# A change to a kernel

A Trainium2 kernel in raw Bass. Each change is traced through the code before it is run; then its result is given, and at the end why.

## The inputs

The reference program's inputs, by name, type and shape:

~~~text
x: float32 [32, 32, 256]
itok_B_0_7: int32 [32]
fside_8xS_0: float32 [8, 32]
L0_cond_weights: float32 [8, 32, 32]
L0_ffn_gate_w: float32 [256, 768]
L0_ffn_up_w: float32 [256, 768]
L0_ffn_down_w: float32 [768, 256]
L0_ffn_gate_scale: float32 [768]
L0_ffn_up_scale: float32 [768]
L0_ffn_down_scale: float32 [256]
~~~

## The kernel

This version passes the check below.

~~~python
from contextlib import ExitStack
import concourse.bass as bass
from concourse import mybir
ALU = mybir.AluOpType
ACT = mybir.ActivationFunctionType
BF16 = mybir.dt.bfloat16
F32 = mybir.dt.float32
F32R = mybir.dt.float32r
I32 = mybir.dt.int32
U32 = mybir.dt.uint32
P = 128
def adaln_ffn(
    nc: bass.Bass,
    x: bass.AP,
    subjects: bass.AP,
    consts: bass.AP,
    weights: bass.AP,
    down_scale: bass.AP,
    out: bass.AP,
):
    B, C, T = out.shape
    D = C
    N = 8
    J = P // C
    G = B // J
    KC = T // P
    IC = weights.shape[0]
    HALVES = 2
    TOK = B * D // HALVES
    GH = G // HALVES
    GU = 2 * KC * P
    WCOL = GU + T
    STEPS = IC * HALVES
    LAG = 2
    SLOTS = 4
    BITS = 3
    PAIRS = N // 2
    LAST = 2
    LO_ROW = 32
    WARM = (8, 2, 1, 1)
    STEP = [(i, n) for i in range(IC - 3) for n in range(HALVES)] + [(i, n) for n in range(HALVES)
                                                                     for i in range(IC - 3, IC)]
    HALF_DONE = [max(s for s, (_, m) in enumerate(STEP) if m == n) for n in range(HALVES)]
    assert TOK == 512 and B * C == G * P and weights.shape[2] == WCOL
    EXPONENT = 0x7F800000
    LEAST = 2.0 ** -6
    BELOW = 1.0 - 2.0 ** -15
    SHIFT = 2.0 ** (23 - 3)
    BIAS = N * D
    SCALES = BIAS + D
    CONSTS = SCALES + 2 * IC
    FLAT = G
    out_rows = out.rearrange("(g j) c t -> (j c) g t", j=J)
    with ExitStack() as ctx:
        def sb(name, shape, dt=F32):
            return ctx.enter_context(nc.sbuf_tensor(name, shape, dt))
        def ps(name, shape):
            return ctx.enter_context(nc.psum_tensor(name, shape, F32))
        def sem(name):
            return ctx.enter_context(nc.semaphore(name))
        x_sb = sb("x_sb", [P, G, T])
        subj_i = sb("subj_i", [P, G + B], I32)
        const_in = sb("const_in", [P, CONSTS])
        cond_rep = const_in[:, 0:BIAS].rearrange("p (q e d) -> p q e d", e=2, d=D)
        bias_in = const_in[:, BIAS:BIAS + D]
        scale_col = const_in[:, SCALES:CONSTS]
        down_sc = sb("down_sc", [P, T])
        w_in = sb("w_in", [P, IC, WCOL])
        w_big = sb("w_big", [P, IC, WCOL])
        w_q = sb("w_q", [P, IC, WCOL], F32R)
        bit_of = sb("bit_of", [P, BITS], I32)
        iota_p = sb("iota_p", [P, 1])
        big_least = sb("big_least", [P, 1])
        warm = sb("warm", [P, P], BF16)
        ones_f = sb("ones_f", [P, P])
        ones_r = sb("ones_r", [P, P], F32R)
        pick_b = sb("pick_b", [P, B])
        cond_bd = sb("cond_bd", [P, G, P])
        bits_sb = sb("bits_sb", [P, BITS - 1, G], I32)
        bias_r = sb("bias_r", [P, D], F32R)
        bias_tok = sb("bias_tok", [P, B, D], F32R)
        h_hi = sb("h_hi", [P, HALVES, KC, TOK], F32R)
        h_lo = sb("h_lo", [P, HALVES, KC, TOK], F32R)
        silu = sb("silu", [P, 2, TOK])
        fuse_last = sb("fuse_last", [P, TOK])
        f_hi = sb("f_hi", [P, SLOTS, TOK], F32R)
        f_lo = sb("f_lo", [P, SLOTS, TOK], F32R)
        y_sc = sb("y_sc", [P, G, T])
        res = sb("res", [P, G, T])
        acc = ps("acc", [P, 4, 512])
        gu = ps("gu", [P, 2, 2, 512])
        gu_flat = gu.rearrange("p s w c -> p (s w c)")
        warm_ps = gu[:, 0, 0]
        tree = [gu_flat[:, at:at + 512].rearrange("p (q g d) -> p q g d", g=GH, d=D) for at in (512 + 256, 3 * 512)]
        bits = [acc[:, 3, 0:G].bitcast(I32), bits_sb[:, 0], bits_sb[:, 1]]
        subj_in = sem("subj_in")
        const_ld = sem("const_ld")
        down_sc_ld = sem("down_sc_ld")
        x_ld = [sem(f"x_ld{n}") for n in range(HALVES)]
        w_ld = [sem(f"w_ld{i}") for i in range(IC)]
        warm_set = sem("warm_set")
        iota_made = sem("iota_made")
        ones_set = sem("ones_set")
        least_set = sem("least_set")
        bit_set = sem("bit_set")
        bd_zeroed = sem("bd_zeroed")
        bits_made = sem("bits_made")
        bias_pick_made = sem("bias_pick_made")
        tree_even = [sem(f"tree_even{n}") for n in range(HALVES)]
        tree_level = [sem(f"tree_level{n}") for n in range(HALVES)]
        cond_placed = [sem(f"cond_placed{n}") for n in range(HALVES)]
        bias_hi_made = sem("bias_hi_made")
        bias_lo_made = sem("bias_lo_made")
        bias_placed = sem("bias_placed")
        ones_made = sem("ones_made")
        h_made = sem("h_made")
        h_hi_made = sem("h_hi_made")
        h_lo_made = sem("h_lo_made")
        quant_power = sem("quant_power")
        quant_big = sem("quant_big")
        sum_dve = sem("sum_dve")
        sum_pool = sem("sum_pool")
        quant_dve = sem("quant_dve")
        quant_pool = sem("quant_pool")
        gate_made = sem("gate_made")
        up_made = sem("up_made")
        silu_made = sem("silu_made")
        fuse_made = sem("fuse_made")
        f_hi_made = sem("f_hi_made")
        f_lo_made = sem("f_lo_made")
        down_made = sem("down_made")
        y_made = sem("y_made")
        y_scaled = sem("y_scaled")
        res_dve = sem("res_dve")
        res_pool = sem("res_pool")
        stored = sem("stored")
        block = ctx.enter_context(nc.Block())
        GATE = KC * P
        BIGS = ((0, 0, GU), (1, 0, WCOL), (0, GU, WCOL)) + tuple((i, 0, WCOL) for i in range(2, IC))
        DVE_PIECES = ((0, 0, GATE), (0, GU, WCOL), (2, 0, WCOL), (1, GU, WCOL))
        POOL_PIECES = ((0, GATE, GU), (1, 0, GU)) + tuple((i, 0, WCOL) for i in range(3, IC))
        def big_count(i, lo):
            return 1 + [b for b, (t, l, h) in enumerate(BIGS) if t == i and l <= lo < h][0]
        def wait_quant(eng, i, lo):
            for pieces, done in ((DVE_PIECES, quant_dve), (POOL_PIECES, quant_pool)):
                for e, (t, l, h) in enumerate(pieces):
                    if t == i and l <= lo < h:
                        eng.wait_ge(done, e + 1)
        def fused(s):
            return fuse_last if s == STEPS - 1 else gu[:, s % 2, 1]
        @block.sync
        def _(sp):
            def load_x(n):
                sp.dma_start(x_sb[:, n * GH:(n + 1) * GH], x[n]).then_inc(x_ld[n], 16)
            def load_w(i):
                sp.dma_start(w_in[:, i], weights[i]).then_inc(w_ld[i], 16)
            sp.dma_start(const_in[:], consts).then_inc(const_ld, 16)
            load_x(0)
            load_w(1)
            load_x(1)
            for i in range(2, IC):
                load_w(i)
            sp.dma_start(down_sc[:], down_scale.partition_broadcast(P)).then_inc(down_sc_ld, 16)
            for m0, m1, pool_tiles, dve_tiles in ((0, 2, 1, 1), (2, 4, 2, 2), (4, 5, 3, 2), (5, 7, 4, 3), (7, 8, 4, 4)):
                sp.wait_ge(res_pool, pool_tiles)
                sp.wait_ge(res_dve, dve_tiles)
                sp.dma_start(out_rows[:, m0:m1], res[:, m0:m1]).then_inc(stored, 16)
            sp.wait_ge(stored, 16 * 5)
        @block.scalar
        def _(act):
            act.dma_start(subj_i[:], subjects).then_inc(subj_in, 16)
            act.dma_start(w_in[:, 0], weights[0]).then_inc(w_ld[0], 16)
            def big(b):
                i, lo, hi = BIGS[b]
                act.wait_ge(quant_power, 1 + max(i, 0 if b == 0 else 1))
                nc.scalar.activation(w_big[:, i, lo:hi], w_big[:, i, lo:hi], ACT.Relu, bias=big_least[:],
                                     scale=BELOW * SHIFT).then_inc(quant_big, 1)
            nc.scalar.preload_act_table(ACT.Silu)
            act.wait_ge(const_ld, 16)
            nc.scalar.copy(tree[0][:, 2:PAIRS], cond_rep[:, 2:PAIRS, 0].unsqueeze(2).to_broadcast([P, 2, GH, D])
                           ).then_inc(tree_even[0], 1)
            nc.scalar.copy(tree[1], cond_rep[:, :, 0].unsqueeze(2).to_broadcast([P, PAIRS, GH, D])
                           ).then_inc(tree_even[1], 1)
            def place(n):
                groups = slice(n * GH, (n + 1) * GH)
                act.wait_ge(tree_level[n], BITS)
                for j in range(0, 2):
                    rows = slice(j * C, (j + 1) * C)
                    nc.scalar.copy(cond_bd[rows, groups, j * D:(j + 1) * D],
                                   tree[n][rows, 0]).then_inc(cond_placed[n], 1)
            def high_of_h(n, k):
                act.wait_ge(h_made, KC * n + k + 1)
                nc.scalar.copy(h_hi[:, n, k], acc[:, KC * n + k]).then_inc(h_hi_made, 1)
            act.wait_ge(bd_zeroed, 1)
            act.wait_ge(least_set, 1)
            place(0)
            big(0)
            high_of_h(0, 0)
            big(1)
            place(1)
            high_of_h(0, 1)
            big(2)
            high_of_h(1, 0)
            high_of_h(1, 1)
            def silu_of(s):
                act.wait_ge(gate_made, s + 1)
                if s >= 2:
                    act.wait_ge(fuse_made, s - 1)
                i = STEP[s][0]
                nc.scalar.activation(silu[:, s % 2], gu[:, s % 2, 0], ACT.Silu,
                                     scale=scale_col[:, i:i + 1]).then_inc(silu_made, 1)
            def round_of(s, cols, count):
                act.wait_ge(fuse_made, count)
                if s >= SLOTS:
                    act.wait_ge(down_made, s - SLOTS + 1)
                nc.scalar.copy(f_hi[:, s % SLOTS, cols], fused(s)[:, cols]).then_inc(f_hi_made, 1)
            for s in range(STEPS):
                silu_of(s)
                if s < 2:
                    big(s + 3)
                elif s in (3, 4):
                    big(s + 2)
                if s < STEPS - 1:
                    round_of(s, slice(0, TOK), s + 1)
            for q in range(LAST):
                round_of(STEPS - 1, slice(q * TOK // LAST, (q + 1) * TOK // LAST), STEPS + q)
        @block.gpsimd
        def _(pool):
            nc.gpsimd.iota(iota_p[:], [[0, 1]], base=0, channel_multiplier=1,
                           allow_small_or_imprecise_dtypes=True).then_inc(iota_made, 1)
            pool.wait_ge(iota_made, 1)
            nc.gpsimd.iota(iota_p[LO_ROW:2 * LO_ROW], [[0, 1]], base=0, channel_multiplier=1,
                           allow_small_or_imprecise_dtypes=True).then_inc(iota_made, 1)
            pool.wait_ge(iota_made, 2)
            pool.wait_ge(const_ld, 16)
            nc.gpsimd.tensor_copy(bias_r[:], bias_in).then_inc(bias_hi_made, 1)
            pool.wait_ge(bias_hi_made, 1)
            nc.gpsimd.tensor_tensor(bias_r[LO_ROW:2 * LO_ROW], bias_in[LO_ROW:2 * LO_ROW],
                                    bias_r[LO_ROW:2 * LO_ROW].bitcast(F32), ALU.subtract).then_inc(bias_lo_made, 1)
            pool.wait_ge(bias_pick_made, 1)
            pool.wait_ge(bias_lo_made, 1)
            for n in range(HALVES):
                batches = slice(n * TOK // D, (n + 1) * TOK // D)
                shape = [P, TOK // D, D]
                nc.gpsimd.tensor_tensor(bias_tok[:, batches], pick_b[:, batches].unsqueeze(2).to_broadcast(shape),
                                        bias_r[:].bitcast(F32).unsqueeze(1).to_broadcast(shape),
                                        ALU.mult).then_inc(bias_placed, 1)
            for e, (i, lo, hi) in enumerate(POOL_PIECES):
                pool.wait_ge(quant_big, big_count(i, lo))
                nc.gpsimd.tensor_tensor(w_in[:, i, lo:hi], w_in[:, i, lo:hi], w_big[:, i, lo:hi],
                                        ALU.add).then_inc(sum_pool, 1)
                pool.wait_ge(sum_pool, e + 1)
                nc.gpsimd.tensor_tensor(w_q[:, i, lo:hi], w_in[:, i, lo:hi], w_big[:, i, lo:hi],
                                        ALU.subtract).then_inc(quant_pool, 1)
            for m, scaled in ((1, 1), (2, 2), (4, 3), (5, 4)):
                pool.wait_ge(x_ld[m // GH], 16)
                pool.wait_ge(y_scaled, scaled)
                nc.gpsimd.tensor_tensor(res[:, m], y_sc[:, m], x_sb[:, m], ALU.add).then_inc(res_pool, 1)
        @block.vector
        def _(dve):
            def power(i, lo=0, hi=WCOL):
                dve.wait_ge(w_ld[i], 16)
                nc.vector.tensor_scalar(w_big[:, i, lo:hi].bitcast(U32), w_in[:, i, lo:hi].bitcast(U32), EXPONENT,
                                        0, ALU.bitwise_and, ALU.bitwise_or).then_inc(quant_power, 1)
            def add_big(e):
                i, lo, hi = DVE_PIECES[e]
                dve.wait_ge(quant_big, big_count(i, lo))
                nc.vector.tensor_tensor(w_in[:, i, lo:hi], w_in[:, i, lo:hi], w_big[:, i, lo:hi],
                                        ALU.add).then_inc(sum_dve, 1)
            def take_big(e):
                i, lo, hi = DVE_PIECES[e]
                dve.wait_ge(sum_dve, e + 1)
                nc.vector.tensor_tensor(w_q[:, i, lo:hi], w_in[:, i, lo:hi], w_big[:, i, lo:hi],
                                        ALU.subtract).then_inc(quant_dve, 1)
            nc.vector.memset(warm[:].bitcast(U32), 0).then_inc(warm_set, 1)
            nc.vector.memset(ones_f[:], 1.0).then_inc(ones_set, 1)
            nc.vector.memset(big_least[:], LEAST * SHIFT).then_inc(least_set, 1)
            for k in range(BITS):
                nc.vector.memset(bit_of[:, k:k + 1], 1 << k).then_inc(bit_set, 1)
            nc.vector.memset(cond_bd[:], 0.0).then_inc(bd_zeroed, 1)
            dve.wait_ge(ones_set, 1)
            nc.vector.tensor_copy(ones_r[:], ones_f[:]).then_inc(ones_made, 1)
            dve.wait_ge(subj_in, 16)
            dve.wait_ge(bit_set, BITS)
            nc.vector.tensor_tensor(bits[0], subj_i[:, 0:G], bit_of[:, 0:1].to_broadcast([P, G]),
                                    ALU.bitwise_and).then_inc(bits_made, 1)
            nc.vector.tensor_tensor(bits_sb[:], subj_i[:, 0:G].unsqueeze(1).to_broadcast([P, BITS - 1, G]),
                                    bit_of[:, 1:BITS].unsqueeze(2).to_broadcast([P, BITS - 1, G]),
                                    ALU.bitwise_and).then_inc(bits_made, 1)
            dve.wait_ge(iota_made, 2)
            nc.vector.tensor_tensor(pick_b[:], subj_i[:, FLAT:FLAT + B], iota_p[:].to_broadcast([P, B]),
                                    ALU.is_equal).then_inc(bias_pick_made, 1)
            def select(n):
                groups = slice(n * GH, (n + 1) * GH)
                for k in range(BITS):
                    left = PAIRS >> k
                    if k == 0:
                        dve.wait_ge(tree_even[n], 2 - n)
                        to = tree[n]
                        data = cond_rep[:, :, 1].unsqueeze(2).to_broadcast([P, PAIRS, GH, D])
                    else:
                        dve.wait_ge(tree_level[n], k)
                        step = 1 << (k - 1)
                        to = tree[n][:, 0:PAIRS:2 * step]
                        data = tree[n][:, step:PAIRS:2 * step]
                    mask = bits[k][:, groups].unsqueeze(1).unsqueeze(3).to_broadcast([P, left, GH, D])
                    nc.vector.copy_predicated(to, mask, data).then_inc(tree_level[n], 1)
            def place(n):
                groups = slice(n * GH, (n + 1) * GH)
                dve.wait_ge(tree_level[n], BITS)
                for j in range(2, J):
                    rows = slice(j * C, (j + 1) * C)
                    nc.vector.tensor_copy(cond_bd[rows, groups, j * D:(j + 1) * D],
                                          tree[n][rows, 0]).then_inc(cond_placed[n], 1)
            dve.wait_ge(const_ld, 16)
            nc.vector.tensor_copy(tree[0][:, 0:2], cond_rep[:, 0:2, 0].unsqueeze(2).to_broadcast([P, 2, GH, D])
                                  ).then_inc(tree_even[0], 1)
            dve.wait_ge(bits_made, 2)
            select(0)
            dve.wait_ge(bd_zeroed, 1)
            place(0)
            power(0)
            power(1)
            select(1)
            place(1)
            add_big(0)
            take_big(0)
            def rest_of_h(n):
                for k in range(KC):
                    dve.wait_ge(h_hi_made, KC * n + k + 1)
                    nc.vector.tensor_tensor(h_lo[:, n, k], acc[:, KC * n + k], h_hi[:, n, k].bitcast(F32),
                                            ALU.subtract).then_inc(h_lo_made, 1)
            rest_of_h(0)
            rest_of_h(1)
            power(2)
            def fuse_of(s, cols):
                dve.wait_ge(up_made, s + 1)
                dve.wait_ge(silu_made, s + 1)
                i = STEP[s][0]
                nc.vector.scalar_tensor_tensor(
                    fused(s)[:, cols], gu[:, s % 2, 1, cols], scale_col[:, IC + i:IC + i + 1],
                    silu[:, s % 2, cols], ALU.mult, ALU.mult).then_inc(fuse_made, 1)
            def rest_of(s, cols, count):
                dve.wait_ge(f_hi_made, count)
                if s >= SLOTS:
                    dve.wait_ge(down_made, s - SLOTS + 1)
                nc.vector.tensor_tensor(f_lo[:, s % SLOTS, cols], fused(s)[:, cols],
                                        f_hi[:, s % SLOTS, cols].bitcast(F32),
                                        ALU.subtract).then_inc(f_lo_made, 1)
            whole = slice(0, TOK)
            def scale_y(m0, m1):
                col = (m0 % 2) * T
                nc.vector.tensor_tensor(y_sc[:, m0:m1],
                                        acc[:, m0 // 2, col:col + (m1 - m0) * T].rearrange("p (m t) -> p m t", t=T),
                                        down_sc[:].unsqueeze(1).to_broadcast([P, m1 - m0, T]),
                                        ALU.mult).then_inc(y_scaled, 1)
            def add_x(m, count):
                dve.wait_ge(y_scaled, count)
                nc.vector.tensor_tensor(res[:, m], y_sc[:, m], x_sb[:, m], ALU.add).then_inc(res_dve, 1)
            for s in range(STEPS - 1):
                fuse_of(s, whole)
                if s == 0:
                    add_big(1)
                    take_big(1)
                elif s == 2:
                    take_big(2)
                elif s == 3:
                    add_big(3)
                    take_big(3)
                rest_of(s, whole, s + 1)
                if s == 0:
                    power(3)
                elif s == 1:
                    add_big(2)
                elif s == 2:
                    power(4)
                    power(5)
            dve.wait_ge(down_sc_ld, 16)
            for n in range(HALVES):
                dve.wait_ge(x_ld[n], 16)
            dve.wait_ge(down_made, HALF_DONE[0] + 1)
            scale_y(0, 2)
            scale_y(2, 4)
            add_x(0, 1)
            pieces = [slice(q * TOK // LAST, (q + 1) * TOK // LAST) for q in range(LAST)]
            for q in range(LAST):
                fuse_of(STEPS - 1, pieces[q])
            for q in range(LAST):
                rest_of(STEPS - 1, pieces[q], STEPS + q)
            add_x(3, 2)
            dve.wait_ge(y_made, 2)
            scale_y(4, 5)
            scale_y(5, 6)
            dve.wait_ge(y_made, 4)
            scale_y(6, 8)
            add_x(6, 5)
            add_x(7, 5)
        @block.tensor
        def _(pe):
            def keep_warm(count):
                for _ in range(count):
                    nc.tensor.matmul(warm_ps, warm[:], warm[:].unsqueeze(1).to_broadcast([P, TOK // P, P]), start=True, stop=True)
            pe.wait_ge(warm_set, 1)
            keep_warm(WARM[0])
            for k in range(BITS):
                pe.wait_ge(tree_level[0], k + 1)
                keep_warm(WARM[k + 1])
            for n in range(HALVES):
                pe.wait_ge(cond_placed[n], J)
                pe.wait_ge(x_ld[n], 16)
                for k in range(KC):
                    bank = acc[:, KC * n + k]
                    for g in range(GH):
                        nc.tensor.matmul(bank[:, g * P:(g + 1) * P], x_sb[:, n * GH + g, k * P:(k + 1) * P],
                                         cond_bd[:, n * GH + g], start=(g == 0), stop=False,
                                         skip_group_check=True)
                    if k == 0:
                        pe.wait_ge(ones_made, 1)
                        pe.wait_ge(bias_placed, n + 1)
                    nc.tensor.matmul(bank, ones_r[:], bias_tok[:, n * TOK // D:(n + 1) * TOK // D],
                                     start=False, stop=True, skip_group_check=True).then_inc(h_made, 1)
            GU_ORDER = (((0, 0), (1, 0), (0, 1), (1, 1)), ((0, 0), (0, 1), (1, 0), (1, 1)))
            def gate_up(s):
                i, n = STEP[s]
                if s >= 2:
                    pe.wait_ge(silu_made, s - 1)
                wait_quant(pe, i, 0)
                for v, part in GU_ORDER[s < 2]:
                    h, h_sem = ((h_hi, h_hi_made), (h_lo, h_lo_made))[v]
                    if part == 1 and v == 0 and i == 0:
                        wait_quant(pe, i, GATE)
                    if part == 1 and v == 0 and s >= 2:
                        pe.wait_ge(f_lo_made, s - 1)
                    for k in range(KC):
                        if s < 2:
                            pe.wait_ge(h_sem, KC * n + k + 1)
                        col = (part * KC + k) * P
                        last = nc.tensor.matmul(gu[:, s % 2, part], w_q[:, i, col:col + P], h[:, n, k],
                                                start=(v == 0 and k == 0), stop=(v == 1 and k == KC - 1))
                    if v == 1:
                        last.then_inc((gate_made, up_made)[part], 1)
            def down_tile(s, v, m):
                i, n = STEP[s]
                tile = n * GH + m
                return nc.tensor.matmul(acc[:, tile // 2, (tile % 2) * T:(tile % 2 + 1) * T],
                                        (f_hi, f_lo)[v][:, s % SLOTS, m * P:(m + 1) * P], w_q[:, i, GU:WCOL],
                                        start=(i == 0 and v == 0 and tile % 2 == 0),
                                        stop=(i == IC - 1 and v == 1), skip_group_check=True)
            def down(s):
                i, n = STEP[s]
                wait_quant(pe, i, GU)
                pe.wait_ge(f_hi_made, s + 1)
                for m in range(GH):
                    down_tile(s, 0, m)
                pe.wait_ge(f_lo_made, s + 1)
                for m in range(GH):
                    last = down_tile(s, 1, m)
                last.then_inc(down_made, 1)
            for s in range(STEPS):
                gate_up(s)
                if s >= LAG:
                    down(s - LAG)
            down(STEPS - 2)
            for q in range(LAST):
                pe.wait_ge(f_hi_made, STEPS + q)
                for m in range(q * GH // LAST, (q + 1) * GH // LAST):
                    down_tile(STEPS - 1, 0, m)
                pe.wait_ge(f_lo_made, STEPS + q)
                for m in range(q * GH // LAST, (q + 1) * GH // LAST):
                    down_tile(STEPS - 1, 1, m).then_inc(y_made, 1)
def _layouts(inputs):
    import numpy as np
    x = np.asarray(inputs["x"])
    subjects = np.asarray(inputs["itok_B_0_7"]).reshape(-1)
    bias = np.asarray(inputs["fside_8xS_0"])
    cond = np.asarray(inputs["L0_cond_weights"])
    gate, up, down = (np.asarray(inputs[f"L0_ffn_{n}_w"]) for n in ("gate", "up", "down"))
    scales = [np.asarray(inputs[f"L0_ffn_{n}_scale"]) for n in ("gate", "up")]
    b, c, t = x.shape
    n, _, d = cond.shape
    j = P // c
    g = b // j
    kc, ic = t // P, gate.shape[1] // P
    halves = x.reshape(2, g // 2, j, c, t).transpose(0, 2, 3, 1, 4).reshape(2, P, g // 2, t)
    own = np.repeat(subjects.reshape(g, j).T, c, axis=0)
    subj = np.concatenate([own, np.tile(subjects[None], (P, 1))], axis=1)
    cond_rows = np.tile(cond.transpose(1, 0, 2).reshape(c, n * d), (j, 1))
    bias_rows = np.zeros((P, d), bias.dtype)
    bias_rows[0:n] = bias
    bias_rows[32:32 + n] = bias
    scale_cols = np.concatenate([s.reshape(ic, P).T for s in scales], axis=1)
    consts = np.concatenate([cond_rows, bias_rows, scale_cols], axis=1)
    parts = [w.reshape(kc, P, ic, P).transpose(2, 1, 0, 3).reshape(ic, P, kc * P) for w in (gate, up)]
    weights = np.concatenate([*parts, down.reshape(ic, P, t)], axis=2)
    return {"x": halves, "subjects": subj, "consts": consts, "weights": weights,
            "down_scale": np.asarray(inputs["L0_ffn_down_scale"])}
def kernel(**inputs):
    import numpy as _np
    import concourse.bacc as _bacc
    from concourse import mybir as _mybir
    from concourse.bass_utils import run_bass_kernel_spmd as _run
    nc = _bacc.Bacc("TRN2", target_bir_lowering=False, num_devices=1)
    arrays, args = {}, []
    for name, a in _layouts(inputs).items():
        a = _np.ascontiguousarray(a)
        arrays[f"in_{name}_dram"] = a
        args.append(nc.dram_tensor(f"in_{name}_dram", a.shape, _mybir.dt.from_np(a.dtype), kind="ExternalInput").ap())
    shape = _np.asarray(inputs["x"]).shape
    args.append(nc.dram_tensor("out_0_dram", shape, _mybir.dt.float32, kind="ExternalOutput").ap())
    adaln_ffn(nc, *args)
    r = _run(nc, [arrays], core_ids=[0])
    return r.results[0]["out_0_dram"]
~~~

## The check

Each version is built for the chip and then run in the instruction-level simulator with its race detector on. The run must end, and the outputs must be finite and agree with the reference within bounds. A version can fail by a data race, a semaphore race, a deadlock, NaN or inf, wrong values, a read of memory that it has not written, or a refusal by the build. The simulator fills memory that was never written with NaN and refuses most reads of bytes that still belong to an earlier tile.

## Change 1, to the kernel above

~~~diff
--- before.py
+++ after.py
@@ -12,6 +12,7 @@
 def adaln_ffn(
     nc: bass.Bass,
     x: bass.AP,
+    x_by_tile: bass.AP,
     subjects: bass.AP,
     consts: bass.AP,
     weights: bass.AP,
@@ -59,6 +60,7 @@
         def sem(name):
             return ctx.enter_context(nc.semaphore(name))
         x_sb = sb("x_sb", [P, G, T])
+        x_res = sb("x_res", [P, G, T])
         subj_i = sb("subj_i", [P, G + B], I32)
         const_in = sb("const_in", [P, CONSTS])
         cond_rep = const_in[:, 0:BIAS].rearrange("p (q e d) -> p q e d", e=2, d=D)
@@ -75,8 +77,7 @@
         ones_f = sb("ones_f", [P, P])
         ones_r = sb("ones_r", [P, P], F32R)
         pick_b = sb("pick_b", [P, B])
-        cond_bd = sb("cond_bd", [P, G, P])
-        bits_sb = sb("bits_sb", [P, BITS - 1, G], I32)
+        tree = sb("tree", [P, HALVES, PAIRS, GH, D])
         bias_r = sb("bias_r", [P, D], F32R)
         bias_tok = sb("bias_tok", [P, B, D], F32R)
         h_hi = sb("h_hi", [P, HALVES, KC, TOK], F32R)
@@ -89,13 +90,19 @@
         res = sb("res", [P, G, T])
         acc = ps("acc", [P, 4, 512])
         gu = ps("gu", [P, 2, 2, 512])
-        gu_flat = gu.rearrange("p s w c -> p (s w c)")
         warm_ps = gu[:, 0, 0]
-        tree = [gu_flat[:, at:at + 512].rearrange("p (q g d) -> p q g d", g=GH, d=D) for at in (512 + 256, 3 * 512)]
-        bits = [acc[:, 3, 0:G].bitcast(I32), bits_sb[:, 0], bits_sb[:, 1]]
+        bits_ps = acc[:, 3, 0:BITS * G].bitcast(I32).rearrange("p (k g) -> p k g", g=G)
+        def h_ps(n):
+            banks = gu.rearrange("p s w c -> p (s w) c") if n == 0 else acc
+            return banks[:, :, 0:KC * GH * D].rearrange("p j (k g d) -> p k j g d", k=KC, g=GH)
+        def two_row_tiles(n, u):
+            return h_ps(n)[:, :, 2 * u:2 * u + 2].rearrange("p k j g d -> p k j (g d)")
+        def two_of(h, n, u):
+            return h[:, n].rearrange("p k (j c) -> p k j c", j=J)[:, :, 2 * u:2 * u + 2]
         subj_in = sem("subj_in")
         const_ld = sem("const_ld")
         down_sc_ld = sem("down_sc_ld")
+        x_res_ld = sem("x_res_ld")
         x_ld = [sem(f"x_ld{n}") for n in range(HALVES)]
         w_ld = [sem(f"w_ld{i}") for i in range(IC)]
         warm_set = sem("warm_set")
@@ -103,12 +110,10 @@
         ones_set = sem("ones_set")
         least_set = sem("least_set")
         bit_set = sem("bit_set")
-        bd_zeroed = sem("bd_zeroed")
         bits_made = sem("bits_made")
         bias_pick_made = sem("bias_pick_made")
         tree_even = [sem(f"tree_even{n}") for n in range(HALVES)]
         tree_level = [sem(f"tree_level{n}") for n in range(HALVES)]
-        cond_placed = [sem(f"cond_placed{n}") for n in range(HALVES)]
         bias_hi_made = sem("bias_hi_made")
         bias_lo_made = sem("bias_lo_made")
         bias_placed = sem("bias_placed")
@@ -151,7 +156,7 @@
         @block.sync
         def _(sp):
             def load_x(n):
-                sp.dma_start(x_sb[:, n * GH:(n + 1) * GH], x[n]).then_inc(x_ld[n], 16)
+                sp.dma_start(x_sb[:, n * GH:(n + 1) * GH], x_by_tile[n]).then_inc(x_ld[n], 16)
             def load_w(i):
                 sp.dma_start(w_in[:, i], weights[i]).then_inc(w_ld[i], 16)
             sp.dma_start(const_in[:], consts).then_inc(const_ld, 16)
@@ -160,6 +165,7 @@
             load_x(1)
             for i in range(2, IC):
                 load_w(i)
+            sp.dma_start(x_res[:], x.rearrange("(m j) c t -> (j c) m t", j=J)).then_inc(x_res_ld, 16)
             sp.dma_start(down_sc[:], down_scale.partition_broadcast(P)).then_inc(down_sc_ld, 16)
             for m0, m1, pool_tiles, dve_tiles in ((0, 2, 1, 1), (2, 4, 2, 2), (4, 5, 3, 2), (5, 7, 4, 3), (7, 8, 4, 4)):
                 sp.wait_ge(res_pool, pool_tiles)
@@ -177,27 +183,17 @@
                                      scale=BELOW * SHIFT).then_inc(quant_big, 1)
             nc.scalar.preload_act_table(ACT.Silu)
             act.wait_ge(const_ld, 16)
-            nc.scalar.copy(tree[0][:, 2:PAIRS], cond_rep[:, 2:PAIRS, 0].unsqueeze(2).to_broadcast([P, 2, GH, D])
+            nc.scalar.copy(tree[:, 0, 2:PAIRS], cond_rep[:, 2:PAIRS, 0].unsqueeze(2).to_broadcast([P, 2, GH, D])
                            ).then_inc(tree_even[0], 1)
-            nc.scalar.copy(tree[1], cond_rep[:, :, 0].unsqueeze(2).to_broadcast([P, PAIRS, GH, D])
+            nc.scalar.copy(tree[:, 1], cond_rep[:, :, 0].unsqueeze(2).to_broadcast([P, PAIRS, GH, D])
                            ).then_inc(tree_even[1], 1)
-            def place(n):
-                groups = slice(n * GH, (n + 1) * GH)
-                act.wait_ge(tree_level[n], BITS)
-                for j in range(0, 2):
-                    rows = slice(j * C, (j + 1) * C)
-                    nc.scalar.copy(cond_bd[rows, groups, j * D:(j + 1) * D],
-                                   tree[n][rows, 0]).then_inc(cond_placed[n], 1)
             def high_of_h(n, k):
-                act.wait_ge(h_made, KC * n + k + 1)
-                nc.scalar.copy(h_hi[:, n, k], acc[:, KC * n + k]).then_inc(h_hi_made, 1)
-            act.wait_ge(bd_zeroed, 1)
+                act.wait_ge(h_made, n + 1)
+                nc.scalar.copy(two_of(h_hi, n, k), two_row_tiles(n, k)).then_inc(h_hi_made, 1)
             act.wait_ge(least_set, 1)
-            place(0)
             big(0)
             high_of_h(0, 0)
             big(1)
-            place(1)
             high_of_h(0, 1)
             big(2)
             high_of_h(1, 0)
@@ -253,9 +249,9 @@
                 nc.gpsimd.tensor_tensor(w_q[:, i, lo:hi], w_in[:, i, lo:hi], w_big[:, i, lo:hi],
                                         ALU.subtract).then_inc(quant_pool, 1)
             for m, scaled in ((1, 1), (2, 2), (4, 3), (5, 4)):
-                pool.wait_ge(x_ld[m // GH], 16)
+                pool.wait_ge(x_res_ld, 16)
                 pool.wait_ge(y_scaled, scaled)
-                nc.gpsimd.tensor_tensor(res[:, m], y_sc[:, m], x_sb[:, m], ALU.add).then_inc(res_pool, 1)
+                nc.gpsimd.tensor_tensor(res[:, m], y_sc[:, m], x_res[:, m], ALU.add).then_inc(res_pool, 1)
         @block.vector
         def _(dve):
             def power(i, lo=0, hi=WCOL):
@@ -277,15 +273,12 @@
             nc.vector.memset(big_least[:], LEAST * SHIFT).then_inc(least_set, 1)
             for k in range(BITS):
                 nc.vector.memset(bit_of[:, k:k + 1], 1 << k).then_inc(bit_set, 1)
-            nc.vector.memset(cond_bd[:], 0.0).then_inc(bd_zeroed, 1)
             dve.wait_ge(ones_set, 1)
             nc.vector.tensor_copy(ones_r[:], ones_f[:]).then_inc(ones_made, 1)
             dve.wait_ge(subj_in, 16)
             dve.wait_ge(bit_set, BITS)
-            nc.vector.tensor_tensor(bits[0], subj_i[:, 0:G], bit_of[:, 0:1].to_broadcast([P, G]),
-                                    ALU.bitwise_and).then_inc(bits_made, 1)
-            nc.vector.tensor_tensor(bits_sb[:], subj_i[:, 0:G].unsqueeze(1).to_broadcast([P, BITS - 1, G]),
-                                    bit_of[:, 1:BITS].unsqueeze(2).to_broadcast([P, BITS - 1, G]),
+            nc.vector.tensor_tensor(bits_ps, subj_i[:, 0:G].unsqueeze(1).to_broadcast([P, BITS, G]),
+                                    bit_of[:].unsqueeze(2).to_broadcast([P, BITS, G]),
                                     ALU.bitwise_and).then_inc(bits_made, 1)
             dve.wait_ge(iota_made, 2)
             nc.vector.tensor_tensor(pick_b[:], subj_i[:, FLAT:FLAT + B], iota_p[:].to_broadcast([P, B]),
@@ -296,39 +289,30 @@
                     left = PAIRS >> k
                     if k == 0:
                         dve.wait_ge(tree_even[n], 2 - n)
-                        to = tree[n]
+                        to = tree[:, n]
                         data = cond_rep[:, :, 1].unsqueeze(2).to_broadcast([P, PAIRS, GH, D])
                     else:
                         dve.wait_ge(tree_level[n], k)
                         step = 1 << (k - 1)
-                        to = tree[n][:, 0:PAIRS:2 * step]
-                        data = tree[n][:, step:PAIRS:2 * step]
-                    mask = bits[k][:, groups].unsqueeze(1).unsqueeze(3).to_broadcast([P, left, GH, D])
+                        to = tree[:, n, 0:PAIRS:2 * step]
+                        data = tree[:, n, step:PAIRS:2 * step]
+                    mask = bits_ps[:, k, groups].unsqueeze(1).unsqueeze(3).to_broadcast([P, left, GH, D])
                     nc.vector.copy_predicated(to, mask, data).then_inc(tree_level[n], 1)
-            def place(n):
-                groups = slice(n * GH, (n + 1) * GH)
-                dve.wait_ge(tree_level[n], BITS)
-                for j in range(2, J):
-                    rows = slice(j * C, (j + 1) * C)
-                    nc.vector.tensor_copy(cond_bd[rows, groups, j * D:(j + 1) * D],
-                                          tree[n][rows, 0]).then_inc(cond_placed[n], 1)
             dve.wait_ge(const_ld, 16)
-            nc.vector.tensor_copy(tree[0][:, 0:2], cond_rep[:, 0:2, 0].unsqueeze(2).to_broadcast([P, 2, GH, D])
+            nc.vector.tensor_copy(tree[:, 0, 0:2], cond_rep[:, 0:2, 0].unsqueeze(2).to_broadcast([P, 2, GH, D])
                                   ).then_inc(tree_even[0], 1)
-            dve.wait_ge(bits_made, 2)
+            dve.wait_ge(bits_made, 1)
             select(0)
-            dve.wait_ge(bd_zeroed, 1)
-            place(0)
             power(0)
             power(1)
             select(1)
-            place(1)
             add_big(0)
             take_big(0)
             def rest_of_h(n):
                 for k in range(KC):
                     dve.wait_ge(h_hi_made, KC * n + k + 1)
-                    nc.vector.tensor_tensor(h_lo[:, n, k], acc[:, KC * n + k], h_hi[:, n, k].bitcast(F32),
+                    nc.vector.tensor_tensor(two_of(h_lo, n, k), two_row_tiles(n, k),
+                                            two_of(h_hi, n, k).bitcast(F32),
                                             ALU.subtract).then_inc(h_lo_made, 1)
             rest_of_h(0)
             rest_of_h(1)
@@ -356,7 +340,7 @@
                                         ALU.mult).then_inc(y_scaled, 1)
             def add_x(m, count):
                 dve.wait_ge(y_scaled, count)
-                nc.vector.tensor_tensor(res[:, m], y_sc[:, m], x_sb[:, m], ALU.add).then_inc(res_dve, 1)
+                nc.vector.tensor_tensor(res[:, m], y_sc[:, m], x_res[:, m], ALU.add).then_inc(res_dve, 1)
             for s in range(STEPS - 1):
                 fuse_of(s, whole)
                 if s == 0:
@@ -376,8 +360,7 @@
                     power(4)
                     power(5)
             dve.wait_ge(down_sc_ld, 16)
-            for n in range(HALVES):
-                dve.wait_ge(x_ld[n], 16)
+            dve.wait_ge(x_res_ld, 16)
             dve.wait_ge(down_made, HALF_DONE[0] + 1)
             scale_y(0, 2)
             scale_y(2, 4)
@@ -406,19 +389,24 @@
                 pe.wait_ge(tree_level[0], k + 1)
                 keep_warm(WARM[k + 1])
             for n in range(HALVES):
-                pe.wait_ge(cond_placed[n], J)
+                pe.wait_ge(tree_level[n], BITS)
                 pe.wait_ge(x_ld[n], 16)
+                h_out = h_ps(n)
                 for k in range(KC):
-                    bank = acc[:, KC * n + k]
                     for g in range(GH):
-                        nc.tensor.matmul(bank[:, g * P:(g + 1) * P], x_sb[:, n * GH + g, k * P:(k + 1) * P],
-                                         cond_bd[:, n * GH + g], start=(g == 0), stop=False,
-                                         skip_group_check=True)
-                    if k == 0:
-                        pe.wait_ge(ones_made, 1)
-                        pe.wait_ge(bias_placed, n + 1)
-                    nc.tensor.matmul(bank, ones_r[:], bias_tok[:, n * TOK // D:(n + 1) * TOK // D],
-                                     start=False, stop=True, skip_group_check=True).then_inc(h_made, 1)
+                        for j in range(J):
+                            rows = slice(j * C, (j + 1) * C)
+                            nc.tensor.matmul(h_out[:, k, j, g], x_sb[rows, n * GH + g, k * P:(k + 1) * P],
+                                             tree[rows, n, 0, g], start=(k == 0 and g == 0), stop=False,
+                                             skip_group_check=True)
+                pe.wait_ge(ones_made, 1)
+                pe.wait_ge(bias_placed, n + 1)
+                own = bias_tok[:, n * TOK // D:(n + 1) * TOK // D].rearrange("p (j g) d -> p j g d", j=J)
+                for j in range(J):
+                    last = nc.tensor.matmul(h_out[:, :, j], ones_r[:],
+                                            own[:, j].unsqueeze(1).to_broadcast([P, KC, GH, D]),
+                                            start=False, stop=True, skip_group_check=True)
+                last.then_inc(h_made, 1)
             GU_ORDER = (((0, 0), (1, 0), (0, 1), (1, 1)), ((0, 0), (0, 1), (1, 0), (1, 1)))
             def gate_up(s):
                 i, n = STEP[s]
@@ -431,9 +419,11 @@
                         wait_quant(pe, i, GATE)
                     if part == 1 and v == 0 and s >= 2:
                         pe.wait_ge(f_lo_made, s - 1)
+                    if s < 2:
+                        pe.wait_ge(h_sem, KC * (n + 1))
+                    if s == 0 and v == 0:
+                        pe.wait_ge(h_lo_made, 1)
                     for k in range(KC):
-                        if s < 2:
-                            pe.wait_ge(h_sem, KC * n + k + 1)
                         col = (part * KC + k) * P
                         last = nc.tensor.matmul(gu[:, s % 2, part], w_q[:, i, col:col + P], h[:, n, k],
                                                 start=(v == 0 and k == 0), stop=(v == 1 and k == KC - 1))
@@ -481,8 +471,8 @@
     j = P // c
     g = b // j
     kc, ic = t // P, gate.shape[1] // P
-    halves = x.reshape(2, g // 2, j, c, t).transpose(0, 2, 3, 1, 4).reshape(2, P, g // 2, t)
-    own = np.repeat(subjects.reshape(g, j).T, c, axis=0)
+    halves = x.reshape(2, j, g // 2, c, t).transpose(0, 1, 3, 2, 4).reshape(2, P, g // 2, t)
+    own = np.repeat(subjects.reshape(2, j, g // 2).transpose(1, 0, 2).reshape(j, g), c, axis=0)
     subj = np.concatenate([own, np.tile(subjects[None], (P, 1))], axis=1)
     cond_rows = np.tile(cond.transpose(1, 0, 2).reshape(c, n * d), (j, 1))
     bias_rows = np.zeros((P, d), bias.dtype)
@@ -492,7 +482,7 @@
     consts = np.concatenate([cond_rows, bias_rows, scale_cols], axis=1)
     parts = [w.reshape(kc, P, ic, P).transpose(2, 1, 0, 3).reshape(ic, P, kc * P) for w in (gate, up)]
     weights = np.concatenate([*parts, down.reshape(ic, P, t)], axis=2)
-    return {"x": halves, "subjects": subj, "consts": consts, "weights": weights,
+    return {"x": x, "x_by_tile": halves, "subjects": subj, "consts": consts, "weights": weights,
             "down_scale": np.asarray(inputs["L0_ffn_down_scale"])}
 def kernel(**inputs):
     import numpy as _np
~~~

### Trace

1. The hunks, in order.
 - Signature: `x_by_tile` is added; `x` is now meant to be raw.
 - SBUF: `x_res` and `tree` are added; `cond_bd` and `bits_sb` go.
 - PSUM views: `bits_ps` in `acc` bank 3; `h_ps(0)` over the four `gu` banks, `h_ps(1)` over the four `acc` banks; `two_row_tiles` and `two_of` pair row tiles.
 - Semaphores: `x_res_ld` is added; `bd_zeroed` and `cond_placed` go.
 - Sync: `load_x` reads `x_by_tile`; a DMA fills `x_res`.
 - Scalar: tree copies go to SBUF, `place` goes, `high_of_h` has a new wait and shape.
 - Pool: the residual add reads `x_res`.
 - Vector: one bits instruction, a `tree` in SBUF, no `place`, a new `rest_of_h`, and `add_x` from `x_res`.
 - Tensor: four K=32 row-tile matmuls per (k, g), with bias per bank; `gate_up` gets new waits.
 - Host: batch order within a half becomes (j, g), and the dict gains a key.

2. Sizes. `rows` slices, `LO_ROW` and the stores up to tile 8 fit C=D=32, J=4, G=8, GH=4, B=32. `acc[:, KC * n + k]` over four banks gives KC=2, T=256. `power(5)` as the last power gives IC=6, so STEPS=12 and WCOL=768. The three weight buffers take 55296 B per partition. `x_res` is 8192 B, `tree` is 4096 B, and `cond_bd` returns 4096 B. Growth is about 8 KiB on roughly 131 KiB, far below the usable size.

3. Arguments. The dict order is x, x_by_tile, subjects, consts, weights, down_scale, which equals the signature order. `x_by_tile` has shape (2, 128, 4, 256), so `x_by_tile[n]` matches `x_sb[:, n*4:(n+1)*4]`.

4. Does the new batch order stay consistent? `x.reshape(2, j, g // 2, c, t)` puts batch 16n+4j+g on rows (j, c), group g. `own` is reshaped to [j, 4n+g] and repeated 32 times, so each row's mask is for that batch. In `bias_tok`, batch 16n+4j+g is at `own[:, j]`, index g, after `"p (j g) d -> p j g d"`. `two_of` puts bank j at tokens 128j+32g+d, which is the half's batch times 32 plus d. `down_tile` m takes tokens 128m onward, so tile 4n+m holds batches 4(4n+m) to +3. `out_rows` uses "(g j)" and `x_res` uses "(m j)", both batch = 4·tile+row block. All agree. The residual therefore needs the separate `x_res`, and both `add_x` and the pool add use it.

5. The select tree. `bits_ps` is [P, 3, 8] in `acc[:, 3, 0:24]`, written as int32, a 4-byte dtype, with both inputs from SBUF. `dve.wait_ge(bits_made, 1)` matches the one increment. In `copy_predicated` only the mask comes from PSUM; the Trainium skill (PSUM) allows VectorE one PSUM tensor input. At k=0 the target is [P,4,4,32]; at k=1 pairs 0,2 take from 1,3; at k=2 pair 0 takes from 2. `left` is 4, 2, 1, so shapes agree. `tree[:, 0]` is filled by ACT (pairs 2,3) and DVE (pairs 0,1), and k=0 waits for both with `2 - n` = 2. `tree[:, 1]` has one writer and a wait of 1. Later levels wait on `tree_level[n]`. Every byte has a writer.

6. The removed `place`. Its readers were the PE matmuls; they now read `tree[rows, n, 0, g]` behind `pe.wait_ge(tree_level[n], BITS)`. While the PE reads half 0, `select(1)` writes only `tree[:, 1]`. The waits on `bd_zeroed` go with `cond_bd`; `big` keeps `least_set`.

7. h matmuls. Operands are [32,128] and [32,32], both starting at partition 32j. The tensor-engine page gives 0/32/64/96 as legal starts, so j=3 fits. Row tiles of one tiling mode must not write the same quadrant of a bank at one time: output `h_out[:, k, j, g]` always lies in bank j at columns (k·4+g)·32. Tile j therefore owns bank j, and tiles in flight together differ in bank. Before them, warm matmuls write `gu` bank 0 with all rows; those use every row group, tile 0's included, and PE matmuls complete in program order.

8. Accumulation. For each j, start is set only at k=0, g=0, clearing bank j across the four quadrants, as M=128. Trips (0,1) to (1,3) find clear bits at their own 32 columns and overwrite. The bias matmul has `start=False` and covers [P,2,4,32], 256 columns in one bank, all with bits set, so it adds. Its moving operand has the same shape. `ones_made` and `bias_placed` n+1 precede it. All 256 columns read later are written. `h_made` increments on the last bias matmul, which covers earlier banks because matmuls finish in program order.

9. Does h(1) overwrite the masks in bank 3 too early? The PE waits `tree_level[0]` at 3 and `tree_level[1]` at 3, each raised on completion by the instruction that read the masks. No reader is left. At that time ACT and DVE may read h(0), which is in `gu`, not `acc`. Conversely h(0) is written to `gu` while `select(1)` reads `acc` bank 3. No bank is shared.

10. Reads of h. `high_of_h(n, u)` waits `h_made` n+1 and reads banks 2u, 2u+1 as [P,2,2,128], three free dimensions; reading several banks in one instruction is allowed by the advanced-details page. The write through `two_of` has the same shape. `rest_of_h` with k=u waits `h_hi_made` 2n+u+1 before reading the same banks, while ACT is already on another pair. ACT at (0,1) uses banks 2,3 and DVE at (0,0) uses 0,1: no collision.

11. Does `gate_up(0)` overwrite h(0) in `gu`? Step 0 writes banks 0 and 1. It waits `h_hi_made` 2, so both ACT reads are done, and `h_lo_made` 1, so the DVE read of banks 0,1 is done. DVE may still read banks 2,3, untouched here. At v=1 it waits `h_lo_made` 2. Step 1 is (0, 1) and writes banks 2,3 after that wait on the same engine. Its own data needs `h_hi_made` 4 and `h_lo_made` 4, both waited for. Since each copy fills both k for half the tokens, waiting for the full KC·(n+1) is what is required, and it is there.

12. `acc` reuse. `down(0)` comes after `gate_up(2)`, so after `gate_up(1)` waited `h_lo_made` 4, which implies all h(1) reads ended. The start at tile 0 of bank 0 is safe; banks 1 to 3 likewise.

13. Cycles. DVE runs select(0), power(0), power(1), select(1), then waits for `big(0)`. ACT's `big(0)` needs `quant_power` 1; `high_of_h(0, 0)` needs PE with tree half 0, x half 0 and bias, whose pool inputs need only `bias_pick_made` and constants. `big(1)` and `big(2)` need `quant_power` 2, raised before DVE blocks. `high_of_h(1, 0)` needs `select(1)`, already issued ahead of `add_big(0)`. The chain advances. `x_res_ld` rises once by 16 from one DMA without a prior wait.

14. Weighing. No fault is found. The riskiest new access is `gate_up` writing `gu` banks still holding h(0), closed by `pe.wait_ge(h_lo_made, 1)` for banks 0,1 and the v=1 wait at 2 for banks 2,3. The row tiles, closed by one bank per j, come next. The forecast is a pass; the remaining doubt is the builder's handling of K=32 fp32 matmuls at partition 96.

Verdict before the run: it passes the check (chance of passing: 83 in 100).

### Result

The version passed the check. It also gave the right result on a Trainium2 chip.

## Why change 1 passed

A near version failed with a data race:

~~~text
RaceCondition: Single-core race (core 0)
READ(h_hi) without proper synchronization with prior op WRITE(h_hi) which is Activation instruction #8, but this READ is only synchronized with Activation instructions through #6.
Prior Instruction I-94 : ACT TensorCopy wait:S[h_made]>=1 out=[dt.float32r@h_hi_set+256:[[2048, 128], [512, 2], [1, 256]]] in=[dt.float32@gu_set+1024:[[2048, 128], [128, 2], [512, 2], [1, 128]]]  update:S[h_hi_made]++1
[cut]
~~~

From that version to this one:

~~~diff
--- before.py
+++ after.py
@@ -420,7 +420,9 @@
                     if part == 1 and v == 0 and s >= 2:
                         pe.wait_ge(f_lo_made, s - 1)
+                    if s < 2:
+                        pe.wait_ge(h_sem, KC * (n + 1))
+                    if s == 0 and v == 0:
+                        pe.wait_ge(h_lo_made, 1)
                     for k in range(KC):
-                        if s < 2:
-                            pe.wait_ge(h_sem, KC * n + k + 1)
                         col = (part * KC + k) * P
                         last = nc.tensor.matmul(gu[:, s % 2, part], w_q[:, i, col:col + P], h[:, n, k],
~~~

The weakest place is the handover of `h_hi` and `h_lo` to `gate_up`. Each copy now fills `two_of(h_hi, n, k)`: both k, but only half of the tokens. A matmul still reads `h[:, n, k]`, one k over all tokens, so even the k=0 matmul needs both copies. `pe.wait_ge(h_sem, KC * (n + 1))` waits for both.

The near version kept `pe.wait_ge(h_sem, KC * n + k + 1)`, which is 1 for n=0, k=0. The message shows this: I-94 writes `h_hi` at offset 256 as `[512, 2], [1, 256]`, the second token half for both k, while the READ is synchronized only through Activation instruction #6, likely the first copy. The reader is not printed; it is likely the first gate matmul. The rule comes from the code and the message: a count does not cover what a later instruction of that engine writes.

The second added wait, `pe.wait_ge(h_lo_made, 1)`, keeps step 0 from writing `gu` banks 0 and 1 while VectorE still reads h(0) there. Its absence alone was not run; the skill page on PSUM describes such an overlap as a collision.

The trace in hindsight. The forecast was right. Step 11 decided it: it names the full `KC·(n+1)` count, with its reason, and `h_lo_made` 1 for the `gu` banks; the near version's message confirms the first.

Step 2 is false in one number, "roughly 131 KiB": the old SBUF tensors sum to 130980 B per partition, about 128 KiB. With 8 KiB more, the space finding stands.

Step 14's doubt about K=32 fp32 matmuls at partition 96 is settled: the version passed the check and gave the right result on the chip. Step 7's rule of one bank per row tile rests on the skill page, and the chip run agrees with it.

To carry over. When a change makes each producer instruction cover a different slice of a buffer, recount what every consumer's semaphore value guarantees, and when matmul outputs move into banks reused later, check that both reading engines have finished there.
